# A change to a kernel

A Trainium2 kernel in raw Bass. Each change is traced through the code before it is run; then its result is given, and at the end why.

## The reference

~~~python
import numpy as np
import jax
import jax.numpy as jnp
def _softmax(x, axis=-1):
    return jax.nn.softmax(x, axis=axis)
def _gelu(x):
    return jax.nn.gelu(x, approximate=True)
def _silu(x):
    return jax.nn.silu(x)
def _sigmoid(x):
    return jax.nn.sigmoid(x)
def _layernorm(x, axis=-1, eps=1e-05):
    m = jnp.mean(x, axis=axis, keepdims=True)
    v = jnp.var(x, axis=axis, keepdims=True)
    return (x - m) / jnp.sqrt(v + eps)
def _scatter_add(tgt, idx, src, axis=0):
    return tgt.at[idx].add(src)
def _segment_sum(src, seg, n):
    return jax.ops.segment_sum(src, seg, n)
kernel_name = 'mk_macaron_d1_jaxref_r8_93d57e'
def setup_inputs(seed: int=0):
    np.random.seed(seed)
    _w = jnp.asarray
    def _L0_attn_setup():
        import jax, jax.numpy as jnp
        import numpy as np
        B, L, IN_DIM = (4, 256, 128)
        H, D = (16, 64)
        OUT_DIM = 128
        key = jax.random.key(seed)
        k1, k2, k3 = jax.random.split(key, 3)
        inputs = jax.random.normal(k1, (B, L, IN_DIM), dtype=jnp.float32)
        W_qkv = jax.random.normal(k2, (IN_DIM, 3 * H * D), dtype=jnp.float32) * IN_DIM ** (-0.5)
        W_out = jax.random.normal(k3, (H * D, OUT_DIM), dtype=jnp.float32) * (H * D) ** (-0.5)
        return {'inputs': inputs, 'W_qkv': W_qkv, 'W_out': W_out}
    _L0_attn_in = _L0_attn_setup()
    def _L0_ffn_setup():
        import jax, jax.numpy as jnp
        import numpy as np
        E, K = (8, 4)
        B, S, D = (4, 128, 128)
        H = D * 2 * 4 // 3
        def _swiglu(u, w1, w2, w3):
            h = jnp.einsum('...d,hd->...h', u, w1)
            v = jnp.einsum('...d,hd->...h', u, w2)
            return jnp.einsum('...h,dh->...d', jax.nn.sigmoid(h) * h * v, w3)
        key = jax.random.key(seed)
        ks = jax.random.split(key, 9)
        std = 0.02
        return {'x': jax.random.normal(ks[0], (B, S, D), jnp.float32), 'Wg': jax.random.normal(ks[1], (E, D), jnp.float32) * std, 'routing_bias': jnp.zeros((E,), jnp.float32), 'W1': jax.random.normal(ks[2], (E, H, D), jnp.float32) * std, 'W2': jax.random.normal(ks[3], (E, H, D), jnp.float32) * std, 'W3': jax.random.normal(ks[4], (E, D, H), jnp.float32) * std, 'Ws1': jax.random.normal(ks[5], (H, D), jnp.float32) * std, 'Ws2': jax.random.normal(ks[6], (H, D), jnp.float32) * std, 'Ws3': jax.random.normal(ks[7], (D, H), jnp.float32) * std}
    _L0_ffn_in = _L0_ffn_setup()
    _d = {'L0_attn_inputs': _L0_attn_in['inputs'], 'L0_attn_W_qkv': _L0_attn_in['W_qkv'], 'L0_attn_W_out': _L0_attn_in['W_out'], 'L0_ffn_Wg': _L0_ffn_in['Wg'], 'L0_ffn_routing_bias': _L0_ffn_in['routing_bias'], 'L0_ffn_W1': _L0_ffn_in['W1'], 'L0_ffn_W2': _L0_ffn_in['W2'], 'L0_ffn_W3': _L0_ffn_in['W3'], 'L0_ffn_Ws1': _L0_ffn_in['Ws1'], 'L0_ffn_Ws2': _L0_ffn_in['Ws2'], 'L0_ffn_Ws3': _L0_ffn_in['Ws3']}
    _x0 = _d['L0_attn_inputs']
    _d['L0_attn_inputs'] = jax.random.normal(jax.random.fold_in(jax.random.key(seed), 1), (4, 512, 128), dtype=_x0.dtype)
    del _x0
    return _d
def reference(L0_attn_inputs, L0_attn_W_qkv, L0_attn_W_out, L0_ffn_Wg, L0_ffn_routing_bias, L0_ffn_W1, L0_ffn_W2, L0_ffn_W3, L0_ffn_Ws1, L0_ffn_Ws2, L0_ffn_Ws3):
    def _L0_attn_ref(inputs, W_qkv, W_out):
        import jax, jax.numpy as jnp
        import numpy as np
        B, L, IN_DIM = (4, 256, 128)
        H, D = (16, 64)
        OUT_DIM = 128
        b, l, _ = inputs.shape
        qkv = inputs @ W_qkv
        q, k, v = jnp.split(qkv, 3, axis=-1)
        q = q.reshape(b, l, H, D)
        k = k.reshape(b, l, H, D)
        v = v.reshape(b, l, H, D)
        score = jnp.einsum('bihd,bjhd->bijh', q, k) / D ** 0.5
        mask = jnp.tril(jnp.ones((l, l), dtype=score.dtype))[None, :, :, None]
        masked_score = score * mask + 1e+30 * (mask - 1.0)
        wmat = jax.nn.softmax(masked_score, axis=2)
        out = jnp.einsum('bijh,bjhd->bihd', wmat, v).reshape(b, l, H * D)
        return out @ W_out
    def _L0_ffn_ref(x, Wg, routing_bias, W1, W2, W3, Ws1, Ws2, Ws3):
        import jax, jax.numpy as jnp
        import numpy as np
        E, K = (8, 4)
        B, S, D = (4, 128, 128)
        H = D * 2 * 4 // 3
        def _swiglu(u, w1, w2, w3):
            h = jnp.einsum('...d,hd->...h', u, w1)
            v = jnp.einsum('...d,hd->...h', u, w2)
            return jnp.einsum('...h,dh->...d', jax.nn.sigmoid(h) * h * v, w3)
        gate = jnp.einsum('bsd,ed->bse', x, Wg) + routing_bias
        _, top_idx = jax.lax.top_k(gate, K)
        mask = jax.nn.one_hot(top_idx, E, dtype=gate.dtype).sum(-2)
        masked_gate = jnp.where(mask > 0, gate, -jnp.inf)
        probs = jax.nn.softmax(masked_gate, axis=-1)
        weights = probs * mask
        out = _swiglu(x, Ws1, Ws2, Ws3)
        h1 = jnp.einsum('bsd,ehd->ebsh', x, W1)
        h2 = jnp.einsum('bsd,ehd->ebsh', x, W2)
        eo = jnp.einsum('ebsh,edh->ebsd', jax.nn.sigmoid(h1) * h1 * h2, W3)
        out = out + jnp.einsum('ebsd,bse->bsd', eo, weights)
        return out
    x = L0_attn_inputs
    x = x + 0.5 * _L0_ffn_ref(_layernorm(x, axis=-1), L0_ffn_Wg, L0_ffn_routing_bias, L0_ffn_W1, L0_ffn_W2, L0_ffn_W3, L0_ffn_Ws1, L0_ffn_Ws2, L0_ffn_Ws3)
    x = x + _L0_attn_ref(_layernorm(x, axis=-1), L0_attn_W_qkv, L0_attn_W_out)
    x = x + 0.5 * _L0_ffn_ref(_layernorm(x, axis=-1), L0_ffn_Wg, L0_ffn_routing_bias, L0_ffn_W1, L0_ffn_W2, L0_ffn_W3, L0_ffn_Ws1, L0_ffn_Ws2, L0_ffn_Ws3)
    return x
_drawn_inputs = setup_inputs
def setup_inputs(seed=0):
    import zlib
    import numpy as np
    out = dict(_drawn_inputs(seed))
    spreads = {'L0_ffn_routing_bias': (0.0, 0.8)}
    factors = {'L0_ffn_Wg': 8.0,
     'L0_ffn_W1': 8.0,
     'L0_ffn_W2': 8.0,
     'L0_ffn_W3': 8.0,
     'L0_ffn_Ws1': 6.105,
     'L0_ffn_Ws2': 6.013,
     'L0_ffn_Ws3': 6.045}
    for name, (base, spread) in spreads.items():
        noise = np.random.default_rng([zlib.crc32(name.encode()), seed]).standard_normal(out[name].shape)
        drawn = base * np.exp(spread * noise) if base else spread * noise
        out[name] = jnp.asarray(drawn.astype(out[name].dtype))
    for name, factor in factors.items():
        out[name] = (out[name] * factor).astype(out[name].dtype)
    return out
~~~

## The kernel

This version passes the check below. Parts that the changes do not touch are left out, as marked.

~~~python
from collections import namedtuple
from contextlib import ExitStack
import concourse.bass as bass
from concourse import mybir
F32 = mybir.dt.float32
F32R = mybir.dt.float32r
F16 = mybir.dt.float16
U32 = mybir.dt.uint32
ALU = mybir.AluOpType
ACT = mybir.ActivationFunctionType
AX = mybir.AxisListType
P = 128
LN_EPS = 1e-5
TOP_K = 4
GLU_SCALE = 0.5 * 0.5
MASKED = -8e37
BIG = 3e38
P_SCALE = 4096.0
W_SCALE = 8.0
B, L, D = 4, 512, 128
NT = L // P
E, HID = 8, 341
NE = E + 1
HEAD = 64
INNER = 1024
PAIRS = INNER // P
RAW_TILES = [(j * P, min(P, HID - j * P)) for j in range((HID + P - 1) // P)]
UNITS_ALL = NE * HID
HT = (UNITS_ALL + P - 1) // P
FIRST = [j * P for j in range(HT)]
SIZE = [min(P, UNITS_ALL - u) for u in FIRST]
OWNERS = [list(range(FIRST[j] // HID, (FIRST[j] + SIZE[j] - 1) // HID + 1)) for j in range(HT)]
GROUPS = []
# ... lines 34 to 38 left out
W_CHUNKS = 3 * INNER // 512
WO_CHUNKS = PAIRS // 4
UNITS = [[(0, 3)], [(1, 3)], [(0, 2), (0, 0)], [(1, 2), (1, 0)], [(0, 1), (1, 1)]]
NU = len(UNITS)
SCORED = {0: [3], 2: [2, 0], 4: [1]}
SEGS = []
# ... lines 45 to 50 left out
COLS = [sum((qt + 1) * P for _, qt in unit) for unit in UNITS]
def score_columns(tiles):
    return [(qt, sum((k + 1) * P for k in tiles[:n])) for n, qt in enumerate(tiles)]
FF_SHARES = [(1.0, 0.45, 1.0), (1.0, 0.55, 1.0), (0.8, 0.5, 0.5), (0.8, 0.4, 0.5)]
SPLIT_LAG = 2
DOWN_LAG = 4
ALONE_SHARE = 2
WIDEN_AHEAD = 2
PREPARE_AHEAD = 3
UNIT_WEIGHTS = (0.6, 1.0, 0.8, 1.2, 1.4)
ROUTE_STEPS = (0, 1)
AHEAD_FROM = 10
TURN_LAG, PV_LAG, HEADS_LAG, OUT_LAG, QK_AT = 2, 4, 5, 7, 2
RING_BANKS = 5
DOWN, Y, O = 5, 6, 7
Use = namedtuple("Use", "bank n")
Split = namedtuple("Split", "k use")
class Schedule:
    def __init__(self):
        self.steps = []
# ... lines 71 to 81 left out
        self.halves_left = [None] * 3
        self.widens, self.wide_count = 0, [0] * 3
        self.wide_left = [0] * 3
        self.routed = set()
        self.expert_ready, self.raw_left = {}, {}
        self.probs_left = [None] * 3
        self.qk_ready, self.scored_last, self.heads_of = {}, {}, {}
        self.ranging = self.value_range()
        self.run()
    def add(self, kind, **at):
        at["kind"] = kind
        self.steps.append(at)
        return at
    def bank(self):
        i = self.next_bank
        self.next_bank = (i + 1) % RING_BANKS
        self.bank_uses[i] += 1
        return Use(i, self.bank_uses[i] - 1)
    def split(self, use):
        self.splits += 1
        return Split(self.splits - 1, use)
    def load_expert(self, n):
        self.add("load_expert", n=n, left=self.raw_left.get(n - 2))
    def prepare_expert(self, n):
        tiles = [j for j in range(HT) if OWNERS[j][-1] == n]
        s12 = [self.split(self.bank()) for _ in range(2)]
        use3 = self.bank()
        s3 = [self.split(use3)]
        if SIZE[tiles[-1]] < P:
            s3.append(self.split(use3))
        self.add("prepare", n=n, s12=s12, s3=s3, tiles=tiles)
        self.raw_left[n] = use3
        self.expert_ready[n] = [s.use for s in s12] + [use3]
    def layer_norm(self, b, halves):
        i = self.norms
        self.norms += 1
        self.add("norm_stats", i=i, b=b, stream=self.stream_at[b])
        yield
        self.add("norm_scale", i=i, b=b, xn_left=self.xn_left)
        yield
        s = self.split(self.bank())
        self.add("norm_turn", i=i, s=s, halves=halves, left=self.halves_left[halves])
        self.xn_left = s.use
        self.halves_ready[halves] = s.use
    def router(self, c, halves):
        self.add("gate", c=c, use=self.bank(), halves=halves, ready=self.halves_ready[halves], xn_left=self.xn_left)
        yield
        self.add("route", c=c, use=self.bank())
        self.xn_left = c
        self.routed.add(c)
    def prologue(self, kind, b, c, halves):
        needs = {"ff1": None, "att": ("ff1", b), "ff2": ("att", b)}[kind]
        while self.norming or needs is not None and needs not in self.finished:
            yield "blocked"
        self.norming.append(kind)
        yield from self.layer_norm(b, halves)
        if c != 0:
            yield
        if kind != "att" and c > 0:
            yield from self.router(c, halves)
        self.norming.clear()
    def widen_group(self, c, g, wides):
        n = self.widens % 3
        self.widens += 1
        self.add("widen", c=c, j=GROUPS[g][0], n=n, left=self.wide_left[n])
        self.wide_count[n] += len(OWNERS[GROUPS[g][0]])
        for j in GROUPS[g]:
            wides[j] = (n, self.wide_count[n])
    def hidden(self, c, j, halves, tiles):
        k = self.tiles
        self.tiles += 1
        b1, b2 = self.bank(), self.bank()
        g = self.glu_taken % 4
        self.glu_taken += 1
        self.add("hidden", k=k, c=c, j=j, b1=b1, b2=b2, g=g, g_left=self.glu_left[g], halves=halves,
                 x_ready=self.halves_ready[halves], w_ready=[u for n in OWNERS[j] for u in self.expert_ready[n]])
        tiles[j] = {"k": k, "g": g, "b2": b2, "weighed": 0}
    def weight_hidden(self, c, j, tiles, wides):
        if j not in wides:
            return
        t = tiles[j]
        n, ready = wides.pop(j)
        self.weighed += 1
        t["weighed"] = self.weighed
        self.wide_left[n] = self.weighed
        self.add("weigh_hidden", j=j, g=t["g"], b2=t["b2"], n=n, ready=ready)
    def split_hidden(self, j, tiles):
        t = tiles[j]
        eng = "dve" if not self.beside_attention and j % ALONE_SHARE == 0 else "pool"
        self.lows[eng] += 1
        t["low"] = (eng, self.lows[eng])
        self.glu_left[t["g"]] = ("split", t["k"], t["low"])
        self.add("split_hidden", k=t["k"], j=j, g=t["g"], b2=t["b2"], weighed=t["weighed"], eng=eng)
    def down(self, c, j, tiles):
        t = tiles.pop(j)
        self.add("down", c=c, k=t["k"], j=j, low=t["low"])
# ... lines 178 to 216 left out
        use = self.bank()
# ... lines 218 to 220 left out
    def value_range(self):
        self.add("range_max")
        yield
        self.add("range_scale")
    def project_qk(self, b, p, halves):
        gp = b * PAIRS + p
        s = [self.split(self.bank()) for _ in range(2)]
        self.add("project_qk", gp=gp, p=p, s=s, x_ready=self.halves_ready[halves],
                 left=self.scored_last.get(gp - 2))
        self.qk_ready[gp] = s[1].use, s[0].use
    def attention(self, b, halves, ahead):
        shares = FF_SHARES[b]
        scored, softened, turned = {}, {}, {}
        v_uses = []
        self.project_qk(b, 0, halves)
        for t in range(NT):
            for half in range(INNER // 512):
                s = self.split(self.bank())
                v_uses.append(s.use)
                self.add("project_v", b=b, t=t, half=half, s=s, x_ready=self.halves_ready[halves])
                yield shares[0]
        last = NU * PAIRS
        for n in range(last + OUT_LAG + 1):
            if n % NU == QK_AT and n // NU + 1 < PAIRS:
                self.project_qk(b, n // NU + 1, halves)
                if n // NU + 2 == PAIRS:
                    self.halves_left[halves] = self.steps[-1]["s"][1].use
            gn = b * last + n
            if 0 <= n - TURN_LAG < last:
                m = n - TURN_LAG
                use = self.bank()
                pr = softened.pop(m)
                self.add("turn", n=b * last + m, u=m % NU, use=use, pr=pr)
                self.probs_left[pr] = use
                turned[m] = use
            gp, u = b * PAIRS + n // NU, n % NU
            if n < last and u in SCORED:
                uses = [self.bank() for _ in range(2)]
                self.add("scores", gp=gp, tiles=SCORED[u], uses=uses, qk_ready=self.qk_ready[gp])
                if u == NU - 1:
                    scored[n] = uses
                    self.scored_last[gp] = uses
                else:
                    scored[n], scored[n + 1] = [uses[0]], [uses[1]]
            if 0 <= n - PV_LAG < last:
                m = n - PV_LAG
                self.add("weigh", n=b * last + m, gp=b * PAIRS + m // NU, p=m // NU, u=m % NU, use=turned[m],
                         v_ready=v_uses)
                if m % NU == NU - 1:
                    self.add("divide", gp=b * PAIRS + m // NU, attn_left=self.attn_left)
            if 0 <= n - TURN_LAG < last:
                m = n - TURN_LAG
                self.add("split_turned", n=b * last + m, u=m % NU, s=self.split(turned[m]))
            if n < last:
                pr = softened[n] = gn % 3
                self.add("soften", n=gn, gp=gp, u=u, uses=scored.pop(n), pr=pr, pr_left=self.probs_left[pr])
            if n % NU == 0 and 0 < n <= last:
                self.add("invert_sums", gp=gp - 1)
            m = n - HEADS_LAG
            if m >= 0 and m % NU == NU - 1 and m < last:
                s = self.split(self.bank())
                self.add("turn_heads", gp=b * PAIRS + m // NU, s=s)
                self.attn_left = s.use
                self.heads_of[b * PAIRS + m // NU] = s.use
            m = n - OUT_LAG
            if m >= 0 and m % NU == NU - 1 and m < last:
                gp = b * PAIRS + m // NU
                self.add("project_out", gp=gp, b=b, p=m // NU, use=self.heads_of[gp])
            if n >= last - NU and n % 2 == 0:
                next(ahead, None)
            if n == last + PV_LAG - 1:
                yield None
            yield shares[1] * UNIT_WEIGHTS[n % NU] if n < last else shares[2]
        self.add("att_out", b=b, attn_left=self.attn_left)
        yield shares[2]
        use = self.bank()
        self.add("att_add", b=b, use=use)
        self.attn_left = use
        self.stream_at[b] = use
    def done(self, kind, b):
        self.finished.add((kind, b))
        if kind == "ff2":
            self.add("store", b=b, stream=self.stream_at[b])
# ... lines 304 to 308 left out
        for c, (kind, b) in enumerate(layers):
# ... lines 310 to 340 left out
        def norm_of(b):
            return self.prologue("att", b, None, 2) if b < B else iter(())
# ... lines 343 to 357 left out
    def run(self):
        use = self.bank()
        self.add("gate_weights", use=use)
        self.attn_left = use
        feeds, attends = self.feed_forward_stream(), self.attention_stream()
        while ("ff1", 0) not in self.finished:
            next(feeds)
        self.beside_attention = True
        owed, share = 0.0, 1.0
        while share is not None:
            owed += share
            if owed >= 1.0:
                owed -= 1.0
                next(feeds, None)
            share = next(attends, None)
        self.beside_attention = False
        for _ in feeds:
            pass
class Passing:
    def __init__(self, eng):
        self.eng, self.passed = eng, {}
    def wait_ge(self, sem, value):
        if self.passed.get(sem.name, 0) < value:
            self.passed[sem.name] = value
            self.eng.wait_ge(sem, value)
def macaron(nc, x, w_qkv, w_out, w_gate, routing_bias, w1, w2, w3, ws1, ws2, ws3, out, weight_scratch):
    assert x.shape == (B, L, D) and w1.shape == (E, HID, D) and w_out.shape == (INNER, D)
    steps = Schedule().steps
    with ExitStack() as ctx:
        def sb(name, shape, dt=F32):
            return ctx.enter_context(nc.sbuf_tensor(name, shape, dt))
        def signal(name):
            return ctx.enter_context(nc.semaphore(name))
# ... lines 391 to 393 left out
        wqkvh, wqkvl = sb("wqkvh", [P, 3 * INNER], F32R), sb("wqkvl", [P, 3 * INNER], F32R)
# ... lines 395 to 398 left out
        earlier = sb("earlier", [P, E, E])
        neg_half = sb("neg_half", [P, NT])
        bias_b = sb("bias_b", [P, E])
        w_max = sb("w_max", [P, 3])
        w_top = sb("w_top", [P, 3])
        w_pow = sb("w_pow", [P, 3])
        w_inv = sb("w_inv", [P, 3])
        w_scale = sb("w_scale", [P, 3])
        score_scale = sb("score_scale", [P, 1])
        pv_scale = sb("pv_scale", [P, 1])
        xs = sb("xs", [P, B * NT, D])
        xn = sb("xn", [P, NT, D])
        stats = sb("stats", [P, NT, 6])
# ... lines 412 to 429 left out
        gluh = [sb(f"gluh{i}", [P, L], F32R) for i in range(3)]
        glul = [sb(f"glul{i}", [P, L], F32R) for i in range(3)]
        qk = [[sb(f"{n}{i}", [P, L], F16) for n in ("qh", "ql", "kh", "kl")] for i in range(2)]
        vh, vl = sb("vh", [P, NT, INNER], F16), sb("vl", [P, NT, INNER], F16)
        probs = [sb(f"probs{i}", [P, 512]) for i in range(3)]
        pTh = [sb(f"pTh{i}", [P, 512], F16) for i in range(3)]
        pTl = [sb(f"pTl{i}", [P, 512], F16) for i in range(3)]
        neg_max = sb("neg_max", [P, 2, NT, 2])
        row_sum = sb("row_sum", [P, 2, NT, 2])
        scaled_sum = sb("scaled_sum", [P, 2, NT, 2])
        inv_sum = sb("inv_sum", [P, 2, NT, 2])
        attn = sb("attn", [P, NT, P])
        aTh, aTl = sb("aTh", [P, L], F32R), sb("aTl", [P, L], F32R)
        raw12 = [vh[:, :, :].rearrange("p t n -> p (t n)")[:, i * 1536:(i + 1) * 1536].bitcast(F32)
                 .rearrange("p (w j d) -> p w j d", w=2, j=3) for i in range(2)]
        raw3 = [vl[:, :, :].rearrange("p t n -> p (t n)")[:, i * 1024:(i + 1) * 1024].bitcast(F32)
                for i in range(2)]
        wg_raw = attn[0:E, 0, :]
        yT = attn[:, :, :].rearrange("p t d -> p (t d)")
        psum = [ctx.enter_context(nc.psum_tensor(f"bank{i}", [P, 512], F32)) for i in range(RING_BANKS)]
        psum += [ctx.enter_context(nc.psum_tensor(n, [P, 512], F32)) for n in ("down_bank", "y_bank", "o_bank")]
# ... lines 451 to 458 left out
        filled = [signal(f"filled{i}") for i in range(RING_BANKS)]
        drained = [signal(f"drained{i}") for i in range(8)]
# ... lines 461 to 480 left out
        sums_inverted = signal("sums_inverted")
        w_max_made = signal("w_max_made")
        w_scaled = signal("w_scaled")
        vec = signal("vec")
        def f32(ap):
            return ap.bitcast(F32)
# ... lines 487 to 492 left out
        def attention_weight(c):
            raw = probs[c % 2][:, :]
            if c < W_CHUNKS:
                return columns(w_qkv, c), raw, columns(wqkvh, c), columns(wqkvl, c)
            c -= W_CHUNKS
            return (blocks(w_out.rearrange("(k p) d -> p k d", p=P), c), raw.rearrange("p (k d) -> p k d", k=4),
                    blocks(woh, c), blocks(wol, c))
        raw_loads = [5 + (n * HID % P != 0) for n in range(NE)]
        raw_loaded = lambda n: 16 * sum(raw_loads[n % 2:n + 1:2])
        weights_split = W_CHUNKS + WO_CHUNKS
        q_scale, k_scale, v_scale = (w_scale[:, k:k + 1] for k in range(3))
        def sync(sp):
            q = Passing(sp)
            sp.dma_start(xs[:, 0:NT, :], chunk_of(x, 0)).then_inc(x_in[0], 16)
            sp.dma_start(wg_raw, w_gate).then_inc(small_in, 16)
            sp.dma_start(bias_b[:, :], routing_bias.rearrange("(a n) -> a n", a=1).broadcast_to([P, E])
                         ).then_inc(small_in, 16)
            for b in range(1, B):
                sp.dma_start(xs[:, b * NT:(b + 1) * NT, :], chunk_of(x, b)).then_inc(x_in[b], 16)
            for s in steps:
                kind = s["kind"]
                if kind == "load_expert":
                    n = s["n"]
                    i, left = n % 2, n * HID % P
                    if n >= 2:
                        q.wait_ge(filled[s["left"].bank], s["left"].n + 1)
                    for k, src in enumerate([ws1, ws2] if n == 0 else [w1[n - 1], w2[n - 1]]):
                        sp.dma_start(raw12[i][:, k, 0:2, :], src[0:2 * P, :].rearrange("(j p) d -> p j d", p=P)
                                     ).then_inc(raw_in[i], 16)
                        sp.dma_start(raw12[i][0:HID - 2 * P, k, 2, :], src[2 * P:HID, :]).then_inc(raw_in[i], 16)
                    if left:
                        src = ws3 if n == 1 else w3[n - 2]
                        sp.dma_start(raw3[i][:, 0:left], src[:, HID - left:HID]).then_inc(raw_in[i], 16)
                    sp.dma_start(raw3[i][:, left:left + HID], ws3 if n == 0 else w3[n - 1]).then_inc(raw_in[i], 16)
                elif kind == "load_attention_weight":
                    w = s["w"]
                    if w >= 2:
                        q.wait_ge(weight_low, w - 1)
                    src, raw, _, _ = attention_weight(w)
                    sp.dma_start(raw, src).then_inc(raw_w_in[w % 2], 16)
                elif kind == "route":
                    c, use = s["c"], s["use"]
                    q.wait_ge(drained[use.bank], use.n + 1)
                    sp.dma_start(weight_scratch[c], routeT).then_inc(route_stored, 16)
                elif kind == "widen":
                    c, j, n = s["c"], s["j"], s["n"]
                    q.wait_ge(route_stored, 16 * (c + 1))
                    q.wait_ge(weighed, s["left"])
                    rows = weight_scratch[c].rearrange("(t n) p -> n t p", t=NT)
                    for owner in OWNERS[j]:
                        several = len(OWNERS[j]) > 1
                        u0 = max(owner * HID - FIRST[j], 0) if several else 0
                        u1 = min((owner + 1) * HID - FIRST[j], P) if several else P
                        sp.dma_start(wide[n][u0:u1, :, :], rows[owner:owner + 1].broadcast_to([u1 - u0, NT, P])
                                     ).then_inc(wide_in[n], 16)
                elif kind == "store":
                    b, use = s["b"], s["stream"]
                    q.wait_ge(drained[use.bank], use.n + 1)
                    sp.dma_start(chunk_of(out, b), xs[:, b * NT:(b + 1) * NT, :]).then_inc(stored, 16)
            q.wait_ge(stored, 16 * B)
            q.wait_ge(route_stored, 16 * 2 * B)
# ... lines 554 to 595 left out
        def tensor(pe):
            q = Passing(pe)
            def bank_free(use):
                if use.n:
                    q.wait_ge(drained[use.bank], use.n)
            def drain_of(use):
                q.wait_ge(drained[use.bank], use.n + 1)
            def three_pass(ps, high, low, mhigh, mlow, first=True, last=True):
                pe.matmul(ps, high, mhigh, start=first, stop=False)
                pe.matmul(ps, high, mlow, start=False, stop=False)
                return pe.matmul(ps, low, mhigh, start=False, stop=last)
            for s in steps:
# ... lines 608 to 702 left out
                elif kind == "scores":
# ... lines 704 to 709 left out
                    for n, (qt, at) in enumerate(score_columns(s["tiles"])):
                        queries, keys = slice(qt * P, (qt + 1) * P), slice(0, (qt + 1) * P)
                        for k, (a, b) in enumerate(((qh, kh), (qh, kl), (ql, kh))):
                            for head, use in enumerate(uses):
# ... lines 714 to 716 left out
                                if n + 1 == len(s["tiles"]) and k == 2:
                                    done.then_inc(filled[use.bank])
                elif kind == "turn":
                    use, u, pr = s["use"], s["u"], probs[s["pr"]]
                    q.wait_ge(exps_made, s["n"] + 1)
                    bank_free(use)
                    for k in range(COLS[u] // P):
                        turn = pe.transpose(psum[use.bank][:, k * P:(k + 1) * P], pr[:, k * P:(k + 1) * P],
                                            ident[:, :])
                    turn.then_inc(filled[use.bank])
                elif kind == "weigh":
                    n, p, u = s["n"], s["p"], s["u"]
                    th, tl = pTh[n % 3], pTl[n % 3]
                    drain_of(s["use"])
                    for use in s["v_ready"]:
                        drain_of(use)
                    if u == 0:
                        q.wait_ge(drained[O], s["gp"])
                    for head, qt, at in SEGS[u]:
                        dst = psum[O][:, (qt * 2 + head) * HEAD:(qt * 2 + head + 1) * HEAD]
                        dims = slice(p * P + head * HEAD, p * P + (head + 1) * HEAD)
                        for kt in range(qt + 1):
                            blk = slice(at + kt * P, at + (kt + 1) * P)
                            done = three_pass(dst, th[:, blk], tl[:, blk], vh[:, kt, dims], vl[:, kt, dims],
                                              first=kt == 0, last=kt == qt)
                    done.then_inc(pv_done)
                elif kind == "turn_heads":
                    use = s["s"].use
                    q.wait_ge(drained[O], s["gp"] + 1)
                    bank_free(use)
                    for t in range(NT):
                        turn = pe.transpose(psum[use.bank][:, t * P:(t + 1) * P], attn[:, t, :], ident[:, :])
                    turn.then_inc(filled[use.bank])
                elif kind == "project_out":
                    p = s["p"]
                    drain_of(s["use"])
                    if p == 0:
                        q.wait_ge(drained[Y], s["b"])
                    three_pass(psum[Y][:, :], woh[:, p, :], wol[:, p, :], aTh[:, :], aTl[:, :], first=p == 0,
                               last=p == PAIRS - 1).then_inc(out_done)
                elif kind == "att_add":
                    use = s["use"]
                    q.wait_ge(drained[Y], s["b"] + 1)
                    bank_free(use)
                    for t in range(NT):
# ... lines 762 to 764 left out
        def scalar(act):
            q = Passing(act)
            def high_of(split, src, high, scale=1.0):
                q.wait_ge(filled[split.use.bank], split.use.n + 1)
                act.activation(high, src, ACT.Copy, scale=scale).then_inc(high_made)
            for s in steps:
# ... lines 771 to 804 left out
                elif kind == "hidden":
                    m, b1, g, left = SIZE[s["j"]], s["b1"], glu[s["g"]], s["g_left"]
                    q.wait_ge(filled[b1.bank], b1.n + 1)
                    glu_free(q, left)
                    act.activation(g[0:m, :], psum[b1.bank][0:m, :], ACT.Tanh, scale=0.5).then_inc(tanh_made)
                elif kind == "split_hidden":
                    k, m, g, use = s["k"], SIZE[s["j"]], glu[s["g"]], s["b2"]
                    q.wait_ge(drained[use.bank], use.n + 1)
                    q.wait_ge(weighed, s["weighed"])
                    if k >= 3:
                        q.wait_ge(down_done, k - 2)
                    act.activation(gluh[k % 3][0:m, :], g[0:m, :], ACT.Copy).then_inc(glu_high)
                elif kind == "ff_out":
                    q.wait_ge(down_done, (s["c"] + 1) * HT)
                    glu_free(q, s["g_left"])
                    act.activation(glu[s["g"]][:, :], psum[DOWN][:, :], ACT.Copy, scale=GLU_SCALE
                                   ).then_inc(drained[DOWN])
                elif kind == "project_v":
                    split = s["s"]
                    cols = slice(s["half"] * 512, (s["half"] + 1) * 512)
                    if s["b"]:
                        q.wait_ge(pv_done, s["b"] * NU * PAIRS)
                    high_of(split, psum[split.use.bank][:, :], vh[:, s["t"], cols], v_scale)
                elif kind == "project_qk":
                    bufs = qk[s["gp"] % 2]
                    q.wait_ge(w_scaled, 1)
                    for left in s["left"] or []:
                        q.wait_ge(filled[left.bank], left.n + 1)
# ... lines 833 to 835 left out
                elif kind == "split_turned":
                    n, cols, split = s["n"], COLS[s["u"]], s["s"]
                    if n >= 3:
                        q.wait_ge(pv_done, n - 2)
                    high_of(split, psum[split.use.bank][:, 0:cols], pTh[n % 3][:, 0:cols], P_SCALE)
                elif kind == "soften":
                    u, gp, pr = s["u"], s["gp"], probs[s["pr"]]
                    for use in s["uses"]:
                        q.wait_ge(drained[use.bank], use.n + 1)
                    if u == 0 and gp >= 2:
                        q.wait_ge(sums_inverted, gp - 1)
                    for head, qt, at in SEGS[u]:
                        e = act.activation(pr[:, at:at + (qt + 1) * P], pr[:, at:at + (qt + 1) * P], ACT.Exp,
# ... lines 849 to 861 left out
        def glu_free(q, left):
            if left is None:
                return
            if left[0] == "split":
                _, k, (eng, low) = left
                q.wait_ge(glu_high, k + 1)
                q.wait_ge(low_made[eng], low)
            else:
                q.wait_ge(filled[left.bank], left.n + 1)
        def vector(v):
            q = Passing(v)
            own = [0]
            def chained(instruction):
                instruction.then_inc(vec)
                own[0] += 1
            def chain():
                q.wait_ge(vec, own[0])
            def low_of(split, src, high, low, scale=None, part=None):
                q.wait_ge(high_made, split.k + 1)
                hv = f32(high) if high.dtype == F32R else high
                if scale is None:
                    made = v.tensor_tensor(low, src, hv, ALU.subtract)
                else:
                    made = v.scalar_tensor_tensor(low, src, scale, hv, ALU.mult, ALU.subtract)
                made.then_inc(drained[split.use.bank] if part is None else part)
            def stream_ready(b, use):
                if use is None:
                    q.wait_ge(x_in[b], 16)
                else:
                    q.wait_ge(drained[use.bank], use.n + 1)
            for s in steps:
# ... lines 893 to 978 left out
                elif kind == "hidden":
# ... lines 980 to 983 left out
                    q.wait_ge(filled[b2.bank], b2.n + 1)
                    q.wait_ge(drained[b1.bank], b1.n + 1)
                    v.tensor_tensor(g[0:m, :], g[0:m, :], psum[b2.bank][0:m, :], ALU.mult
                                    ).then_inc(drained[b2.bank])
                elif kind == "split_hidden" and s["eng"] == "dve":
                    k, m, g = s["k"], SIZE[s["j"]], glu[s["g"]]
# ... lines 990 to 994 left out
                elif kind in ("ff_add", "att_add"):
                    b, use = s["b"], s["use"]
                    q.wait_ge(filled[use.bank], use.n + 1)
                    v.tensor_tensor(stream_of(b), stream_of(b), psum[use.bank][:, :], ALU.add
                                    ).then_inc(drained[use.bank])
                elif kind == "range_max":
                    q.wait_ge(weight_low, weights_split)
                    v.tensor_reduce(w_max[:, :], f32(wqkvh[:, :]).rearrange("p (w n) -> p w n", w=3), AX.X, ALU.max,
                                    apply_absolute_value=True).then_inc(w_max_made)
                elif kind == "range_scale":
                    q.wait_ge(w_top_made, 1)
# ... lines 1006 to 1011 left out
                    v.tensor_scalar(score_scale[:, :], w_pow[:, 0:1], w_pow[:, 1:2], -HEAD ** -0.5 / W_SCALE ** 2,
                                    ALU.mult, ALU.mult)
                    chain()
                    v.tensor_scalar(w_scale[:, :], w_inv[:, :], W_SCALE, None, ALU.mult)
                    v.tensor_scalar(pv_scale[:, :], w_inv[:, 2:3], W_SCALE, P_SCALE, ALU.mult, ALU.mult
                                    ).then_inc(w_scaled)
                elif kind == "project_v":
                    split, t = s["s"], s["t"]
                    cols = slice(s["half"] * 512, (s["half"] + 1) * 512)
                    low_of(split, psum[split.use.bank][:, :], vh[:, t, cols], vl[:, t, cols], v_scale)
                elif kind == "project_qk":
                    bufs = qk[s["gp"] % 2]
                    for k, scale in enumerate((q_scale, k_scale)):
                        split = s["s"][k]
                        low_of(split, psum[split.use.bank][:, :], bufs[2 * k][:, :], bufs[2 * k + 1][:, :], scale)
                elif kind == "soften":
                    u, gp, pr = s["u"], s["gp"], probs[s["pr"]]
                    if s["pr_left"]:
                        q.wait_ge(filled[s["pr_left"].bank], s["pr_left"].n + 1)
                    else:
                        q.wait_ge(weight_low, weights_split)
                    for use in s["uses"]:
                        q.wait_ge(filled[use.bank], use.n + 1)
                    for n, (head, qt, at) in enumerate(SEGS[u]):
# ... lines 1036 to 1040 left out
                            scalar=BIG, op0=ALU.add, op1=ALU.min, accum_out=neg_max[:, gp % 2, qt, head:head + 1])
                        if n + 1 == len(SEGS[u]) or len(s["uses"]) > 1:
                            made.then_inc(drained[use.bank])
                elif kind == "split_turned":
                    n, cols, split = s["n"], COLS[s["u"]], s["s"]
                    low_of(split, psum[split.use.bank][:, 0:cols], pTh[n % 3][:, 0:cols], pTl[n % 3][:, 0:cols],
                           P_SCALE)
                elif kind == "divide":
                    gp, left = s["gp"], s["attn_left"]
                    chain()
                    q.wait_ge(pv_done, (gp + 1) * NU)
                    q.wait_ge(filled[left.bank], left.n + 1)
                    v.tensor_tensor(attn[:, :, :].rearrange("p q (h d) -> p (q h) d", h=2),
                                    psum[O][:, :].rearrange("p (s d) -> p s d", d=HEAD),
                                    inv_sum[:, gp % 2].rearrange("p q h -> p (q h)").unsqueeze(2)
                                    .broadcast_to([P, NT * 2, HEAD]), ALU.mult).then_inc(drained[O])
                elif kind == "invert_sums":
                    gp = s["gp"]
                    q.wait_ge(exps_made, (gp + 1) * NU)
                    v.tensor_scalar(scaled_sum[:, gp % 2], row_sum[:, gp % 2], pv_scale[:, 0:1], None, ALU.mult
                                    ).then_inc(sums_inverted)
                    q.wait_ge(sums_inverted, gp + 1)
                    chained(v.reciprocal(inv_sum[:, gp % 2], scaled_sum[:, gp % 2]))
                elif kind == "turn_heads":
                    split = s["s"]
                    low_of(split, psum[split.use.bank][:, :], aTh[:, :], aTl[:, :])
# ... lines 1067 to 1073 left out
_INS = ["L0_attn_inputs", "L0_attn_W_qkv", "L0_attn_W_out", "L0_ffn_Wg", "L0_ffn_routing_bias", "L0_ffn_W1",
        "L0_ffn_W2", "L0_ffn_W3", "L0_ffn_Ws1", "L0_ffn_Ws2", "L0_ffn_Ws3"]
def kernel(**inputs):
# ... lines 1077 to 1081 left out
    for name in _INS:
        a = np.ascontiguousarray(inputs[name])
        arrays[f"in_{name}"] = a
        args.append(nc.dram_tensor(f"in_{name}", a.shape, mybir.dt.from_np(a.dtype), kind="ExternalInput").ap())
    shape = inputs["L0_attn_inputs"].shape
    out = nc.dram_tensor("out", shape, F32, kind="ExternalOutput").ap()
    experts = inputs["L0_ffn_Wg"].shape[0]
    tiles = shape[1] // P
    scratch = nc.dram_tensor("weight_scratch", (3 * shape[0], tiles * (experts + 1), P), F32, kind="Internal").ap()
# ... lines 1091 to 1094 left out
~~~

## The check

Each version is built for the chip and then run in the instruction-level simulator with its race detector on. The run must end, and the outputs must be finite and agree with the reference within bounds. A version can fail by a data race, a semaphore race, a deadlock, NaN or inf, wrong values, a read of memory that it has not written, or a refusal by the build. The simulator fills memory that was never written with NaN and refuses most reads of bytes that still belong to an earlier tile.

## Change 1, to the kernel above

~~~diff
--- before.py
+++ after.py
@@ -60,6 +60,8 @@
 UNIT_WEIGHTS = (0.6, 1.0, 0.8, 1.2, 1.4)
 ROUTE_STEPS = (0, 1)
 AHEAD_FROM = 10
+EXP_LAG = 1
+PROBS = 3
 TURN_LAG, PV_LAG, HEADS_LAG, OUT_LAG, QK_AT = 2, 4, 5, 7, 2
 RING_BANKS = 5
 DOWN, Y, O = 5, 6, 7
@@ -84,7 +86,7 @@
         self.wide_left = [0] * 3
         self.routed = set()
         self.expert_ready, self.raw_left = {}, {}
-        self.probs_left = [None] * 3
+        self.probs_left = [None] * PROBS
         self.qk_ready, self.scored_last, self.heads_of = {}, {}, {}
         self.ranging = self.value_range()
         self.run()
@@ -230,31 +232,32 @@
         self.qk_ready[gp] = s[1].use, s[0].use
     def attention(self, b, halves, ahead):
         shares = FF_SHARES[b]
-        scored, softened, turned = {}, {}, {}
+        scored, softened, exps, turned = {}, {}, {}, {}
         v_uses = []
         self.project_qk(b, 0, halves)
         for t in range(NT):
             for half in range(INNER // 512):
-                s = self.split(self.bank())
+                s = Split(None, self.bank())
                 v_uses.append(s.use)
                 self.add("project_v", b=b, t=t, half=half, s=s, x_ready=self.halves_ready[halves])
                 yield shares[0]
         last = NU * PAIRS
-        for n in range(last + OUT_LAG + 1):
-            if n % NU == QK_AT and n // NU + 1 < PAIRS:
-                self.project_qk(b, n // NU + 1, halves)
-                if n // NU + 2 == PAIRS:
-                    self.halves_left[halves] = self.steps[-1]["s"][1].use
-            gn = b * last + n
-            if 0 <= n - TURN_LAG < last:
-                m = n - TURN_LAG
+        def exponentials(n):
+            m = n - EXP_LAG
+            if 0 <= m < last:
+                self.add("exponentials", n=b * last + m, gp=b * PAIRS + m // NU, u=m % NU, uses=exps.pop(m),
+                         pr=softened[m])
+        def turn(n):
+            m = n - TURN_LAG
+            if 0 <= m < last:
                 use = self.bank()
                 pr = softened.pop(m)
                 self.add("turn", n=b * last + m, u=m % NU, use=use, pr=pr)
                 self.probs_left[pr] = use
                 turned[m] = use
+        def scores(n):
             gp, u = b * PAIRS + n // NU, n % NU
-            if n < last and u in SCORED:
+            if 0 <= n < last and u in SCORED:
                 uses = [self.bank() for _ in range(2)]
                 self.add("scores", gp=gp, tiles=SCORED[u], uses=uses, qk_ready=self.qk_ready[gp])
                 if u == NU - 1:
@@ -262,35 +265,61 @@
                     self.scored_last[gp] = uses
                 else:
                     scored[n], scored[n + 1] = [uses[0]], [uses[1]]
-            if 0 <= n - PV_LAG < last:
-                m = n - PV_LAG
+        def weigh(n):
+            m = n - PV_LAG
+            if 0 <= m < last:
                 self.add("weigh", n=b * last + m, gp=b * PAIRS + m // NU, p=m // NU, u=m % NU, use=turned[m],
                          v_ready=v_uses)
                 if m % NU == NU - 1:
                     self.add("divide", gp=b * PAIRS + m // NU, attn_left=self.attn_left)
-            if 0 <= n - TURN_LAG < last:
-                m = n - TURN_LAG
-                self.add("split_turned", n=b * last + m, u=m % NU, s=self.split(turned[m]))
-            if n < last:
-                pr = softened[n] = gn % 3
-                self.add("soften", n=gn, gp=gp, u=u, uses=scored.pop(n), pr=pr, pr_left=self.probs_left[pr])
-            if n % NU == 0 and 0 < n <= last:
+        def split_turned(n):
+            m = n - TURN_LAG
+            if 0 <= m < last:
+                self.add("split_turned", n=b * last + m, u=m % NU, s=Split(None, turned[m]))
+        def soften(n):
+            gp, u = b * PAIRS + n // NU, n % NU
+            if 0 <= n < last:
+                pr = softened[n] = (b * last + n) % PROBS
+                uses = scored.pop(n)
+                self.add("soften", n=b * last + n, gp=gp, u=u, uses=uses, pr=pr, pr_left=self.probs_left[pr])
+                exps[n] = uses
+        def invert(n):
+            gp = b * PAIRS + n // NU
+            if n % NU == EXP_LAG and NU <= n <= last + EXP_LAG:
                 self.add("invert_sums", gp=gp - 1)
+        def heads(n):
             m = n - HEADS_LAG
             if m >= 0 and m % NU == NU - 1 and m < last:
                 s = self.split(self.bank())
                 self.add("turn_heads", gp=b * PAIRS + m // NU, s=s)
                 self.attn_left = s.use
                 self.heads_of[b * PAIRS + m // NU] = s.use
+        def out(n):
             m = n - OUT_LAG
             if m >= 0 and m % NU == NU - 1 and m < last:
                 gp = b * PAIRS + m // NU
                 self.add("project_out", gp=gp, b=b, p=m // NU, use=self.heads_of[gp])
+        def project(n):
+            if n % NU == QK_AT and n // NU + 1 < PAIRS:
+                self.project_qk(b, n // NU + 1, halves)
+                if n // NU + 2 == PAIRS:
+                    self.halves_left[halves] = self.steps[-1]["s"][1].use
+        for n in range(last + OUT_LAG + 1):
             if n >= last - NU and n % 2 == 0:
                 next(ahead, None)
+            project(n)
             if n == last + PV_LAG - 1:
                 yield None
             yield shares[1] * UNIT_WEIGHTS[n % NU] if n < last else shares[2]
+            exponentials(n)
+            turn(n)
+            scores(n)
+            split_turned(n)
+            soften(n)
+            invert(n)
+            heads(n)
+            out(n)
+            weigh(n)
         self.add("att_out", b=b, attn_left=self.attn_left)
         yield shares[2]
         use = self.bank()
@@ -430,19 +459,18 @@
         gluh = [sb(f"gluh{i}", [P, L], F32R) for i in range(3)]
         glul = [sb(f"glul{i}", [P, L], F32R) for i in range(3)]
         qk = [[sb(f"{n}{i}", [P, L], F16) for n in ("qh", "ql", "kh", "kl")] for i in range(2)]
-        vh, vl = sb("vh", [P, NT, INNER], F16), sb("vl", [P, NT, INNER], F16)
-        probs = [sb(f"probs{i}", [P, 512]) for i in range(3)]
-        pTh = [sb(f"pTh{i}", [P, 512], F16) for i in range(3)]
-        pTl = [sb(f"pTl{i}", [P, 512], F16) for i in range(3)]
+        v32 = sb("v32", [P, NT, INNER])
+        probs = [sb(f"probs{i}", [P, 512]) for i in range(PROBS)]
+        pT = [sb(f"pT{i}", [P, 512]) for i in range(3)]
         neg_max = sb("neg_max", [P, 2, NT, 2])
         row_sum = sb("row_sum", [P, 2, NT, 2])
         scaled_sum = sb("scaled_sum", [P, 2, NT, 2])
         inv_sum = sb("inv_sum", [P, 2, NT, 2])
         attn = sb("attn", [P, NT, P])
         aTh, aTl = sb("aTh", [P, L], F32R), sb("aTl", [P, L], F32R)
-        raw12 = [vh[:, :, :].rearrange("p t n -> p (t n)")[:, i * 1536:(i + 1) * 1536].bitcast(F32)
+        raw12 = [v32[:, :, :].rearrange("p t n -> p (t n)")[:, i * 768:(i + 1) * 768]
                  .rearrange("p (w j d) -> p w j d", w=2, j=3) for i in range(2)]
-        raw3 = [vl[:, :, :].rearrange("p t n -> p (t n)")[:, i * 1024:(i + 1) * 1024].bitcast(F32)
+        raw3 = [v32[:, :, :].rearrange("p t n -> p (t n)")[:, 1536 + i * 512:1536 + (i + 1) * 512]
                 for i in range(2)]
         wg_raw = attn[0:E, 0, :]
         yT = attn[:, :, :].rearrange("p t d -> p (t d)")
@@ -726,7 +754,6 @@
                     turn.then_inc(filled[use.bank])
                 elif kind == "weigh":
                     n, p, u = s["n"], s["p"], s["u"]
-                    th, tl = pTh[n % 3], pTl[n % 3]
                     drain_of(s["use"])
                     for use in s["v_ready"]:
                         drain_of(use)
@@ -737,8 +764,7 @@
                         dims = slice(p * P + head * HEAD, p * P + (head + 1) * HEAD)
                         for kt in range(qt + 1):
                             blk = slice(at + kt * P, at + (kt + 1) * P)
-                            done = three_pass(dst, th[:, blk], tl[:, blk], vh[:, kt, dims], vl[:, kt, dims],
-                                              first=kt == 0, last=kt == qt)
+                            done = pe.matmul(dst, pT[n % 3][:, blk], v32[:, kt, dims], start=kt == 0, stop=kt == qt)
                     done.then_inc(pv_done)
                 elif kind == "turn_heads":
                     use = s["s"].use
@@ -824,7 +850,9 @@
                     cols = slice(s["half"] * 512, (s["half"] + 1) * 512)
                     if s["b"]:
                         q.wait_ge(pv_done, s["b"] * NU * PAIRS)
-                    high_of(split, psum[split.use.bank][:, :], vh[:, s["t"], cols], v_scale)
+                    use = split.use
+                    q.wait_ge(filled[use.bank], use.n + 1)
+                    act.activation(v32[:, s["t"], cols], psum[use.bank][:, :], ACT.Copy).then_inc(drained[use.bank])
                 elif kind == "project_qk":
                     bufs = qk[s["gp"] % 2]
                     q.wait_ge(w_scaled, 1)
@@ -837,8 +865,10 @@
                     n, cols, split = s["n"], COLS[s["u"]], s["s"]
                     if n >= 3:
                         q.wait_ge(pv_done, n - 2)
-                    high_of(split, psum[split.use.bank][:, 0:cols], pTh[n % 3][:, 0:cols], P_SCALE)
-                elif kind == "soften":
+                    use = split.use
+                    q.wait_ge(filled[use.bank], use.n + 1)
+                    act.activation(pT[n % 3][:, 0:cols], psum[use.bank][:, 0:cols], ACT.Copy).then_inc(drained[use.bank])
+                elif kind == "exponentials":
                     u, gp, pr = s["u"], s["gp"], probs[s["pr"]]
                     for use in s["uses"]:
                         q.wait_ge(drained[use.bank], use.n + 1)
@@ -1018,7 +1048,7 @@
                 elif kind == "project_v":
                     split, t = s["s"], s["t"]
                     cols = slice(s["half"] * 512, (s["half"] + 1) * 512)
-                    low_of(split, psum[split.use.bank][:, :], vh[:, t, cols], vl[:, t, cols], v_scale)
+                    pass
                 elif kind == "project_qk":
                     bufs = qk[s["gp"] % 2]
                     for k, scale in enumerate((q_scale, k_scale)):
@@ -1041,10 +1071,6 @@
                             scalar=BIG, op0=ALU.add, op1=ALU.min, accum_out=neg_max[:, gp % 2, qt, head:head + 1])
                         if n + 1 == len(SEGS[u]) or len(s["uses"]) > 1:
                             made.then_inc(drained[use.bank])
-                elif kind == "split_turned":
-                    n, cols, split = s["n"], COLS[s["u"]], s["s"]
-                    low_of(split, psum[split.use.bank][:, 0:cols], pTh[n % 3][:, 0:cols], pTl[n % 3][:, 0:cols],
-                           P_SCALE)
                 elif kind == "divide":
                     gp, left = s["gp"], s["attn_left"]
                     chain()
~~~

### Trace

1. The hunks, in order.
- Constants `EXP_LAG = 1` and `PROBS = 3` are added; `probs_left` gets `PROBS` entries.
- `attention()`: the loop body becomes helper functions. `project_v` and `split_turned` carry `Split(None, use)`. A new step `exponentials` runs one unit after `soften`. `invert_sums` moves to `n % NU == EXP_LAG`. The yields now precede the other calls, with `weigh` last.
- SBUF: `vh`/`vl` become `v32`, `pTh`/`pTl` become `pT`, and `raw12`/`raw3` alias `v32`.
- Tensor engine: `weigh` uses one fp32 matmul instead of `three_pass`.
- Scalar engine: `project_v` and `split_turned` become plain copies that increment `drained`; the Exp branch is keyed on `exponentials`.
- Vector engine: the `project_v` body becomes `pass`; the `split_turned` branch goes.

Lines of `__init__`, `attention_stream`, `feed_forward`, `feed_forward_stream`, `gpsimd`, `kernel` and `scalar` are partly left out.

2. Space and aliases. `vh` plus `vl` took 2 x 4 x 1024 x 2 = 16384 bytes per partition, and `v32` takes 4 x 1024 x 4 = 16384. The six fp16 tiles took 6144 bytes, and three fp32 `pT` tiles take 6144. There is no growth. `raw12` covers fp32 columns 0 to 1535 and `raw3` 1536 to 2559, inside 4096. One `raw3` slot needs at most 127 + 341 = 468 of 512 columns. No overlap among them.

3. Could the new copy into `v32` overwrite raw weights still being read? The copy waits `q.wait_ge(filled[use.bank], use.n + 1)`, an increment by a `project_v` matmul. `run` finishes `("ff1", 0)` before the first `next(attends, None)`, so the expert preparation for that first feed-forward precedes it in the tensor queue. The Trainium skill's TensorE page says matmuls start and complete in program order. The filled wait closes this for the raw reads by that engine.

4. Semaphore counts. `project_v` formerly gave one `drained` increment through `low_of`; now the scalar copy ends `.then_inc(drained[use.bank])`, again one. `split_turned` likewise. Could `high_made` run out of step? `Split(None, ...)` skips `self.splits += 1`, and both matching `high_of` calls are gone, so numbering and increments still match. Successive drains of one bank by different engines are ordered because `bank_free` waits for the earlier count before the refill.

5. Exponentials by hand. Iteration 0: `soften` 0, `exps[0]` set. Iteration 1: `exponentials` pops unit 0 and reads `softened[0]`. Iteration 2: `turn` pops `softened[0]` and waits `exps_made` 1. A middle trip, n = 20: exponentials 19, turn 18, scores 20, split 18, soften 20, weigh 16. Turn 18 needs `exps_made` 19, given by iteration 19. Unit 39 gets its exponentials at 40, its turn at 41, its weigh at 43. No key is missing.

6. Reuse of `probs`. Soften n uses slot n % 3, last used by n - 3. Turn n - 3 sits in iteration n - 1, so `probs_left` already names it, and soften waits on its `filled`. That turn waited for Exp n - 3, so the rewrite comes after both reads. `neg_max[gp % 2]` is rewritten from unit 5gp; this wait proves Exp through 5gp - 3, past pair gp - 2's last unit 5gp - 6.

7. Reuse of `pT`. The copy for n waits `pv_done` n - 2, which includes weigh n - 3. At iteration 20, split 18 waits for 16, meaning weighs 0 to 15; weigh 15 is issued in iteration 19. Reader and writer are ordered, and the wait is met by earlier work.

8. Row sums. `invert_sums` for local pair 0 is at n = 6 and waits `exps_made` 5; Exp 4 is at iteration 5. The last is at n = 41, pair 7, after Exp 39 at iteration 40. Exp for u = 0 of pair 2, at iteration 11, waits `sums_inverted` 1, given at iteration 6. `divide` for pair 0 is at iteration 8 and calls `chain()` after that reciprocal. `turn_heads` follows at 9 and `project_out` at 11. None of these wait on later work in the printed order.

9. Does moving the yields make the ring hang? Scores for u = 0 or 2 leave one bank held until the next iteration's soften. Head turning occurs at n % 5 == 4, outside those gaps, and `project` allocates before the scores of u = 2. Each gap thus holds at most one feed step, perhaps one `ahead` step, and one turn. `yield None` at n = 43 now precedes weigh 39, formerly after it; its consumer in `attention_stream` is left out, so its effect on the next batch stays open.

10. Legality. `pe.matmul(dst, pT[n % 3][:, blk], v32[:, kt, dims], start=kt == 0, stop=kt == qt)` takes two F32 SBUF operands and writes 64 fp32 columns of bank O. The start flag fires on the first key tile of each segment, and each segment's accumulation finishes before the next begins, so clearing bits in the bank harms no open group. `pT` is written over `0:cols` before `weigh`, and `drain_of(s["use"])` orders it. All of `v32` is written by eight copies, waited for through `v_ready`.

11. Values. Do the removed scales balance elsewhere? Old V halves represented V times `v_scale`, where `w_scale` is `w_inv * W_SCALE`. Old probabilities were multiplied by `P_SCALE` = 4096. Their product carried `w_inv[2] * 8 * 4096`. The new copies are `act.activation(v32..., ACT.Copy)` and `act.activation(pT..., ACT.Copy)`, with no scale argument, so bank O holds the unscaled sum of P times V.

12. The divisor is untouched: `v.tensor_scalar(pv_scale[:, :], w_inv[:, 2:3], W_SCALE, P_SCALE, ALU.mult, ALU.mult ...)` and `scaled_sum = row_sum * pv_scale`, then its reciprocal, then `divide` multiplies bank O by it. The old factor cancelled; the new result is the right attention divided by `w_inv[2] * 32768`.

13. Could that factor be 1? `w_inv` is derived per weight group from `w_max` in partly hidden lines. In the passing code it was also the V scale, with the result kept in fp16 `vh`. A factor of one would need `w_inv[2]` = 1/32768, shrinking V to 1/4096 of itself before the fp16 split; `W_qkv` entries have standard deviation 128^-0.5, about 0.09, and a maximum of a few tenths, so a range scale is nowhere near 1/32768. Attention shrinks by at least some thousands. The hunks change neither `project_out` nor `att_add`, and nothing printed restores the factor.

14. Weight of the error. Row 0 of each batch attends only to itself, so its attention output is V itself, of order one, then projected through `W_out` to order one. Dropping that from the residual stream is a large finite error, and the second feed-forward normalises the wrong stream. `row_sum` stays positive and `pv_scale` finite, so nothing points to NaN.

15. Ranking. The printed waits order the new accesses, and the one open point is the early `yield None`, which might at most matter for a hang. The mismatched scale occurs on every schedule. Forecast: the run ends with finite outputs that disagree with the reference because `pv_scale` still divides out scales no longer applied.

Verdict before the run: it gives wrong values (chance of passing: 4 in 100).

### Result

The version gave wrong values.

~~~text
output 0 (4, 512, 128): relative error 9.375e-02 (under 2e-2 is asked for); farthest at (1, 1, 88): -4.286182880401611 for -10.137882232666016
~~~

## Trying a fix

Steps 11 to 13 found this: the error of 9.375e-02, farthest at (1, 1, 88), follows from the `pv_scale` divisor left after both copies lost their scales. The repair drops that factor; doing so in `invert_sums` keeps the plain copies and the `sums_inverted` count.

~~~diff
--- before.py
+++ after.py
@@ -1084,5 +1084,5 @@
                     gp = s["gp"]
                     q.wait_ge(exps_made, (gp + 1) * NU)
-                    v.tensor_scalar(scaled_sum[:, gp % 2], row_sum[:, gp % 2], pv_scale[:, 0:1], None, ALU.mult
+                    v.tensor_scalar(scaled_sum[:, gp % 2], row_sum[:, gp % 2], 1.0, None, ALU.mult
                                     ).then_inc(sums_inverted)
                     q.wait_ge(sums_inverted, gp + 1)
~~~

With the factor 1.0, `inv_sum` is the reciprocal of the plain row sum, which matches the unscaled fp32 probabilities and values in bank O. Instruction counts, waits and SBUF space stay as they were, and `pv_scale` still ends with the `w_scaled` increment. The failed run reached the comparison, so a hang is unlikely. The remaining risk is a second value error in a left-out line that the lost attention term hid. Chance of passing: 93 in 100.

The patched version passed the check.

The passing run confirms that the divisor was the fault. It was a simulator run; the patched version was not run on a chip. The patch cures the arithmetic and gives up no part of the change and no overlap. It leaves `pv_scale` computed but unread in the printed lines and `scaled_sum` a plain copy of `row_sum`. The left-out value error that the forecast allowed for did not show within the check's bounds.

## Why change 1 failed

A factor divided out of a result must have been applied to it; the rule comes from the code's own arithmetic. Before the change, `v_scale` on V's halves and `P_SCALE` on the turned probabilities supplied exactly the product that `pv_scale` put into the row sums, so `divide` cancelled it. No wait or count protects such a pair: every access can be ordered and the result still be scaled wrongly. The size of `w_inv[2]` is computed in left-out lines. A chip running the same arithmetic would return the same wrong attention (not run).

The trace in hindsight. Steps 11 and 12 decided it. Step 13 rests partly on left-out lines for `w_inv` and on a guess at the size of the range scale, though a factor of one is implausible; the patched version passes with only the factor at `invert_sums` changed, which bears out that the factor was not one. It does not show the size that the step gives, "some thousands".

Step 1 is loose about the yields: `next(ahead, None)` and `project(n)` still come before them in the new loop.

Step 9's doubt about `yield None` is settled only for these simulator runs: the failing version ended with values, and the patched version, which keeps that yield where it was, passed.

To carry over. When a change drops a scale from the operands of a product, follow that factor to the place that divides it out, here `pv_scale` inside `invert_sums`, and check that both ends changed together.
